# LSTM plus three-layer FFN: reordered input loads, x/Wx splits moved to other engines, new x-projection pacing, and each chunk's last output step moved into the next chunk

A Trainium2 kernel in raw Bass, reviewed for correctness before it was run.

## The reference

~~~python
import numpy as np
import jax
import jax.numpy as jnp
def _softmax(x, axis=-1):
    return jax.nn.softmax(x, axis=axis)
def _gelu(x):
    return jax.nn.gelu(x, approximate=True)
def _silu(x):
    return jax.nn.silu(x)
def _sigmoid(x):
    return jax.nn.sigmoid(x)
def _layernorm(x, axis=-1, eps=1e-05):
    m = jnp.mean(x, axis=axis, keepdims=True)
    v = jnp.var(x, axis=axis, keepdims=True)
    return (x - m) / jnp.sqrt(v + eps)
def _scatter_add(tgt, idx, src, axis=0):
    return tgt.at[idx].add(src)
def _segment_sum(src, seg, n):
    return jax.ops.segment_sum(src, seg, n)
kernel_name = 'mk_adaln_ffn_d1_seqx_r4_59272d'
def setup_inputs(seed: int=0):
    np.random.seed(seed)
    _w = jnp.asarray
    def _rec_inputs():
        import jax
        import jax.numpy as jnp
        _rk = jax.random.key(seed)
        x = -0.000125 + 0.9999 * jax.random.normal(jax.random.fold_in(_rk, 1), (32, 64, 256), jnp.float32)
        _lenS = 64 - jax.random.randint(jax.random.fold_in(_rk, 7), (32,), 0, max(1, 64 // 4) + 1, jnp.int32)
        _lenS2 = 64 - jax.random.randint(jax.random.fold_in(_rk, 8), (32,), 0, max(1, 64 // 4) + 1, jnp.int32)
        cond_1024 = -0.00493535 + 1.00056 * jax.random.normal(jax.random.fold_in(_rk, 11), (32, 256), jnp.float32)
        return (x, cond_1024)
    x, cond_1024 = _rec_inputs()
    def _L0_cond_setup():
        import jax, jax.numpy as jnp
        import numpy as np
        import math
        N, T, D, H = (64, 128, 256, 256)
        def lstm_forward(x, h0, Wx, Wh, b):
            Hd = h0.shape[1]
            xW = jnp.einsum('ntd,dg->ntg', x, Wx) + b
            c0 = jnp.zeros_like(h0)
            def step(carry, xw_t):
                prev_h, prev_c = carry
                a = xw_t + prev_h @ Wh
                i = jax.nn.sigmoid(a[:, :Hd])
                f = jax.nn.sigmoid(a[:, Hd:2 * Hd])
                o = jax.nn.sigmoid(a[:, 2 * Hd:3 * Hd])
                g = jnp.tanh(a[:, 3 * Hd:])
                next_c = f * prev_c + i * g
                next_h = o * jnp.tanh(next_c)
                return ((next_h, next_c), next_h)
            (_, _), hs = jax.lax.scan(step, (h0, c0), jnp.swapaxes(xW, 0, 1))
            return jnp.swapaxes(hs, 0, 1)
        key = jax.random.key(seed)
        k1, k2, k3, k4 = jax.random.split(key, 4)
        x = jax.random.normal(k1, (N, T, D), dtype=jnp.float32)
        h0 = jax.random.normal(k2, (N, H), dtype=jnp.float32)
        Wx = jax.random.normal(k3, (D, 4 * H), dtype=jnp.float32) / math.sqrt(D)
        Wh = jax.random.normal(k4, (H, 4 * H), dtype=jnp.float32) / math.sqrt(H)
        b = jnp.zeros((4 * H,), dtype=jnp.float32)
        return {'x': x, 'h0': h0, 'Wx': Wx, 'Wh': Wh, 'b': b}
    _L0_cond_all = _L0_cond_setup()
    _L0_cond_in = {k: v for k, v in _L0_cond_all.items() if k in ('Wx', 'Wh', 'b')}
    del _L0_cond_all
    def _L0_ffn_setup():
        import jax, jax.numpy as jnp
        import numpy as np
        import math
        D_IN = 256
        FEATURES = (1024, 1024, 256)
        BATCH, SEQ = (8, 512)
        def _conn_dense(kernel_bool, x):
            w = jnp.where(kernel_bool, jnp.float32(1.0), jnp.float32(-1.0))
            return x @ w
        key = jax.random.key(seed)
        kx, kk0, kk1, kk2 = jax.random.split(key, 4)
        x = jax.random.normal(kx, (BATCH, SEQ, D_IN), dtype=jnp.float32)
        k0 = jax.random.randint(kk0, (2 * D_IN, FEATURES[0]), 0, 2).astype(jnp.bool_)
        k1 = jax.random.randint(kk1, (FEATURES[0], FEATURES[1]), 0, 2).astype(jnp.bool_)
        k2 = jax.random.randint(kk2, (FEATURES[1], FEATURES[2]), 0, 2).astype(jnp.bool_)
        s0 = jnp.asarray(1.0 / math.sqrt(2 * D_IN), dtype=jnp.float32)
        s1 = jnp.asarray(1.0 / math.sqrt(FEATURES[0]), dtype=jnp.float32)
        s2 = jnp.asarray(1.0 / math.sqrt(FEATURES[1]), dtype=jnp.float32)
        return {'x': x, 'k0': k0, 'k1': k1, 'k2': k2, 's0': s0, 's1': s1, 's2': s2}
    _L0_ffn_all = _L0_ffn_setup()
    _L0_ffn_in = {k: v for k, v in _L0_ffn_all.items() if k in ('k0', 'k1', 'k2', 's0', 's1', 's2')}
    del _L0_ffn_all
    return {'x': x, 'cond_1024': cond_1024, 'L0_cond_Wx': _L0_cond_in['Wx'], 'L0_cond_Wh': _L0_cond_in['Wh'], 'L0_cond_b': _L0_cond_in['b'], 'L0_ffn_k0': _L0_ffn_in['k0'], 'L0_ffn_k1': _L0_ffn_in['k1'], 'L0_ffn_k2': _L0_ffn_in['k2'], 'L0_ffn_s0': _L0_ffn_in['s0'], 'L0_ffn_s1': _L0_ffn_in['s1'], 'L0_ffn_s2': _L0_ffn_in['s2']}
def reference(x, cond_1024, L0_cond_Wx, L0_cond_Wh, L0_cond_b, L0_ffn_k0, L0_ffn_k1, L0_ffn_k2, L0_ffn_s0, L0_ffn_s1, L0_ffn_s2):
    import jax
    import jax.numpy as jnp
    def _L0_cond_ref(x, h0, Wx, Wh, b):
        import jax, jax.numpy as jnp
        import numpy as np
        import math
        N, T, D, H = (64, 128, 256, 256)
        def lstm_forward(x, h0, Wx, Wh, b):
            Hd = h0.shape[1]
            xW = jnp.einsum('ntd,dg->ntg', x, Wx) + b
            c0 = jnp.zeros_like(h0)
            def step(carry, xw_t):
                prev_h, prev_c = carry
                a = xw_t + prev_h @ Wh
                i = jax.nn.sigmoid(a[:, :Hd])
                f = jax.nn.sigmoid(a[:, Hd:2 * Hd])
                o = jax.nn.sigmoid(a[:, 2 * Hd:3 * Hd])
                g = jnp.tanh(a[:, 3 * Hd:])
                next_c = f * prev_c + i * g
                next_h = o * jnp.tanh(next_c)
                return ((next_h, next_c), next_h)
            (_, _), hs = jax.lax.scan(step, (h0, c0), jnp.swapaxes(xW, 0, 1))
            return jnp.swapaxes(hs, 0, 1)
        return lstm_forward(x, h0, Wx, Wh, b)
    def _L0_ffn_ref(x, k0, k1, k2, s0, s1, s2):
        import jax, jax.numpy as jnp
        import numpy as np
        import math
        D_IN = 256
        FEATURES = (1024, 1024, 256)
        BATCH, SEQ = (8, 512)
        def _conn_dense(kernel_bool, x):
            w = jnp.where(kernel_bool, jnp.float32(1.0), jnp.float32(-1.0))
            return x @ w
        h = jnp.concatenate([x, -x], axis=-1)
        h = s0 * _conn_dense(k0, h)
        h = jax.nn.relu(h) * 2
        h = s1 * _conn_dense(k1, h)
        h = jax.nn.relu(h) * 2
        h = s2 * _conn_dense(k2, h)
        return h
    x = x + _L0_ffn_ref(_L0_cond_ref(x, cond_1024, L0_cond_Wx, L0_cond_Wh, L0_cond_b), L0_ffn_k0, L0_ffn_k1, L0_ffn_k2, L0_ffn_s0, L0_ffn_s1, L0_ffn_s2)
    return x
_drawn_inputs = setup_inputs
def setup_inputs(seed=0):
    import zlib
    import numpy as np
    out = dict(_drawn_inputs(seed))
    spreads = {'L0_cond_b': (0.0, 0.1)}
    factors = {}
    for name, (base, spread) in spreads.items():
        noise = np.random.default_rng([zlib.crc32(name.encode()), seed]).standard_normal(out[name].shape)
        drawn = base * np.exp(spread * noise) if base else spread * noise
        out[name] = jnp.asarray(drawn.astype(out[name].dtype))
    for name, factor in factors.items():
        out[name] = (out[name] * factor).astype(out[name].dtype)
    return out
~~~

## The kernel before

This version passed the check below.

~~~python
import concourse.bass as bass
from concourse import mybir
from contextlib import ExitStack
F32 = mybir.dt.float32
F32R = mybir.dt.float32r
F16 = mybir.dt.float16
I32 = mybir.dt.int32
U32 = mybir.dt.uint32
U8 = mybir.dt.uint8
ALU = mybir.AluOpType
ACT = mybir.ActivationFunctionType
AX = mybir.AxisListType
P = 128
B = 32
T = 64
NJ = 8
NQ = 4
RING = 13
NWK = 3
NH2 = 2
HS = 1024.0
US_PER_MM_F32 = 0.222
US_PER_MM_F32R = 0.216
class Engine:
    def __init__(self, names, owner):
        self.owner = owner
        self.items = []
        self.names = names
        self.counts = {}
    def put(self, fn, waits=(), name=None, step=1):
        if name is not None:
            role = name[0]
            assert self.owner.setdefault(role, self) is self, role
            self.counts[role] = self.counts.get(role, 0) + step
            assert name not in self.names, name
            self.names[name] = (role, self.counts[role])
        self.items.append((fn, tuple(waits), name, step))
    def emit(self, eng, sems):
        seen = {}
        for fn, waits, name, step in self.items:
            for w in waits:
                role, value = self.names[w]
                if seen.get(role, 0) < value:
                    seen[role] = value
                    eng.wait_ge(sems[role], value)
            ins = fn(eng)
            if name is not None:
                ins.then_inc(sems[name[0]], step)
def lstm_ffn(nc, x0_d, xa_d, xc_d, xr_d, h0_d, wx_d, wh_d, b_d, k0_d, k1_d, k2_d, s_d, out_d):
    ctx = ExitStack()
    with ctx:
        def sb(name, shape, dt):
            return ctx.enter_context(nc.sbuf_tensor(name, shape, dt))
        def pb(name):
            return ctx.enter_context(nc.psum_tensor(name, [P, 512], F32))
        x0 = sb("x0", [P, 2, 128], F32)
        xs_ = sb("xs", [P, 2, 2, 2, 512], F32R)
        wxs = sb("wxs", [P, 2, NJ, 2, 128], F32R)
        h0 = sb("h0", [P, 2, 128], F32)
        w16 = sb("w16", [P, 2, NJ, 2, 128], F16)
        bias = sb("bias", [P, NJ], F32)
        sv = sb("sv", [P, 3], F32)
        sc = sb("sc", [P, 16], F32)
        sc2 = sb("sc2", [P, 2], F32)
        mx = sb("mx", [P, 4], F32)
        sci = sb("sci", [P, 8], I32)
        w0 = sb("w0", [P, 2, 1024], F32R)
        w1 = sb("w1", [P, 8, 1024], F32R)
        w2 = sb("w2", [P, 8, 256], F32R)
        h1 = sb("h1", [P, 8, 2, 512], F32R)
        h2 = sb("h2", [P, NH2, 2, 512], F32R)
        xw = sb("xw", [P, RING, NJ, 128], F32)
        wx = xw[:, 5:7].rearrange("p s (j k) c -> p (s j) k c", k=2)
        xraw = [xw[:, 7 + i].rearrange("p (k a) c -> p k (a c)", k=2) for i in range(2)]
        wh = xw[:, 11:13].rearrange("p s (j k) c -> p (s j) k c", k=2)
        hq = sb("hq", [P, 2, 2, 16, B], F32R)
        h32 = sb("h32", [P, 16, 2, B], F32)
        h16 = sb("h16", [P, 2, 2, 2, B], F16)
        sT = sb("sT", [P, NJ, B], F32)
        aT = sb("aT", [P, NJ, B], F32)
        tT = sb("tT", [P, NJ * B], F32)
        rT = sb("rT", [P, 2, 512], F32)
        biasS = sb("biasS", [P, NJ], F32)
        warm = sb("warm", [P, NJ], F32)
        oP = sb("oP", [P, 2, B], F32)
        vT = sb("vT", [P, 2 * B], F32)
        uT = sb("uT", [P, 2 * B], F32)
        cD = sb("cD", [P, 2 * B], F32)
        tC = sb("tC", [P, 2, B], F32)
        y = sb("y", [P, 2, 512], F32)
        G = [pb("G0"), pb("G1"), pb("G2")]
        ACC = [pb("ACC0"), pb("ACC1")]
        WK = [pb(f"WK{i}") for i in range(NWK)]
        k0w = xw[:, 10].rearrange("p (k h a) c -> p k h (a c)", k=2, h=2).bitcast(U32)
        k1w = xw[:, 9, 0:4].rearrange("p (k a) c -> p k (a c)", k=2).bitcast(U32)
        k2w = xw[:, 9, 4:8].rearrange("p j c -> p (j c)").bitcast(U32)
        k0 = k0w.bitcast(U8)
        k1 = k1w.bitcast(U8)
        k2 = k2w.bitcast(U8)
        names, owner = {}, {}
        pe, act, dve, pool, sp = (Engine(names, owner) for _ in range(5))
        def load(queue, name, dst, src, waits=()):
            queue.put(lambda e, d=dst, s=src: e.dma_start(d, s), waits, name, 16)
        xraw += [y[:, :, :], y[:, :, 0:384]]
        XN = [512, 512, 512, 384]
        for g in range(4):
            load(sp if g % 2 == 0 else act, ("dwh%d" % g, 0), wh[:, 2 * g:2 * g + 2], wh_d[:, 2 * g:2 * g + 2])
        load(act, ("dh0", 0), h0[:, :, 0:B], h0_d)
        load(act, ("db", 0), bias[:, :], b_d[:, :])
        load(sp, ("dx0", 0), x0[:, :, :], x0_d)
        for g in range(4):
            load(sp if g % 2 == 0 else act, ("dwx%d" % g, 0), wx[:, 2 * g:2 * g + 2], wx_d[:, 2 * g:2 * g + 2])
        load(act, ("ds", 0), sv[:, :], s_d[:, :])
        load(sp, ("dxa0", 0), xraw[0], xa_d[:, 0])
        load(sp, ("dk0", 0), k0w, k0_d)
        load(sp, ("dxa1", 0), xraw[1], xa_d[:, 1])
        load(sp, ("dk2", 0), k2w, k2_d)
        pool.put(lambda e: e.memset(h0[:, :, B:128], 0.0), (), ("h0z", 0))
        act.put(lambda e: e.activation(warm[:, :], bias[:, :], ACT.Tanh), [("db", 0)])
        for g in range(4):
            dve.put(lambda e, g=g: e.tensor_reduce(mx[:, g:g + 1], wh[:, 2 * g:2 * g + 2].rearrange("p a b c -> p (a b c)"),
                                                   op=ALU.max, axis=AX.X, apply_absolute_value=True),
                    [("dwh%d" % g, 0)], ("mx", g))
        dve.put(lambda e: e.tensor_reduce(sc[:, 2:3], mx[:, :], op=ALU.max, axis=AX.X), [("mx", 3)], ("mx", 4))
        pool.put(lambda e: e.partition_all_reduce(sc[:, 3:4], sc[:, 2:3], P, bass.bass_isa.ReduceOp.max),
                 [("mx", 4)], ("amx", 0))
        dve.put(lambda e: e.tensor_scalar(sci[:, 0:1], sc[:, 3:4].bitcast(I32), 0x7F800000, None, ALU.bitwise_and),
                [("amx", 0)], ("sc", 0))
        dve.put(lambda e: e.tensor_scalar(sci[:, 1:2], sci[:, 0:1], float(60 << 23), None, ALU.max),
                [("sc", 0)], ("sc", 1))
        for n, (mul, add) in enumerate(((-1.0, 267 << 23), (-1.0, 277 << 23), (1.0, -(24 << 23)))):
            dve.put(lambda e, n=n, mul=mul, add=add: e.tensor_scalar(sci[:, 2 + n:3 + n], sci[:, 1:2], mul,
                                                                     float(add), ALU.mult, ALU.add),
                    [("sc", 1)], ("sc", 2 + n))
        dve.put(lambda e: e.tensor_scalar(sc2[:, :], sci[:, 2:4].bitcast(F32), 2.0, None, ALU.mult), [("sc", 3)],
                ("sc", 5))
        scale, scale2 = sci[:, 2:3].bitcast(F32), sc2[:, 0:1]
        gain, gain2 = sci[:, 3:4].bitcast(F32), sc2[:, 1:2]
        flat = "p a b c -> p (a b c)"
        for i in range(4):
            src = wh[:, 2 * i:2 * i + 2].rearrange(flat)
            hi = w16[:, 0, 2 * i:2 * i + 2].rearrange(flat)
            s = scale2 if i == 0 else scale
            act.put(lambda e, o=hi, s_=src, k=s: e.activation(o, s_, ACT.Copy, scale=k),
                    [("sc", 5), ("dwh%d" % i, 0)], ("whi", i))
        def w_lo(i):
            src = wh[:, 2 * i:2 * i + 2].rearrange(flat)
            hi = w16[:, 0, 2 * i:2 * i + 2].rearrange(flat)
            lo = w16[:, 1, 2 * i:2 * i + 2].rearrange(flat)
            s = scale2 if i == 0 else scale
            dve.put(lambda e, o=lo, s_=src, k=s, h=hi: e.scalar_tensor_tensor(o, s_, k, h, ALU.mult, ALU.subtract),
                    [("whi", i)], ("wlo", i))
        dve.put(lambda e: e.tensor_scalar(biasS[:, 0:2], bias[:, 0:2], gain2, None, ALU.mult), [("sc", 5), ("db", 0)], None)
        dve.put(lambda e: e.tensor_scalar(biasS[:, 2:8], bias[:, 2:8], gain, None, ALU.mult), [("db", 0)],
                ("bs", 0))
        for g in range(4):
            w_lo(g)
        for g in range(4):
            src = wx[:, 2 * g:2 * g + 2].rearrange(flat)
            hi, lo = (wxs[:, part, 2 * g:2 * g + 2].rearrange(flat) for part in range(2))
            if g < 2:
                act.put(lambda e, o=hi, s_=src: e.activation(o, s_, ACT.Copy), [("dwx%d" % g, 0)], ("wxhA", g))
            else:
                pool.put(lambda e, o=hi, s_=src: e.tensor_copy(o, s_), [("dwx%d" % g, 0)], ("wxhP", g))
            dve.put(lambda e, o=lo, s_=src, h=hi: e.tensor_tensor(o, s_, h.bitcast(F32), ALU.subtract),
                    [("wxhA" if g < 2 else "wxhP", g)], ("wxl", g))
        def x_hi(i):
            hi = xs_[:, i % 2, 0, :, 0:XN[i]]
            free = [("XT", i - 2, NJ - 1)] if i >= 2 else []
            act.put(lambda e: e.activation(hi, xraw[i], ACT.Copy), [("dxa%d" % i, 0)] + free, ("xh", i))
        def x_lo(i):
            hi, lo = (xs_[:, i % 2, part, :, 0:XN[i]] for part in range(2))
            pool.put(lambda e: e.tensor_tensor(lo, xraw[i], hi.bitcast(F32), ALU.subtract), [("xh", i)], ("xl", i))
        def x_lo_first(k):
            hi, lo = (xs_[:, 0, part, k, :] for part in range(2))
            dve.put(lambda e: e.tensor_tensor(lo, xraw[0][:, k], hi.bitcast(F32), ALU.subtract), [("xh", 0)],
                    ("xlD", k))
        def x_split(i):
            x_hi(i)
            x_lo(i)
        def load_half(e):
            half_gain.append(e.alloc_register("half_gain"))
            return e.reg_load(half_gain[0], sci[0:1, 4:5])
        half_gain = []
        dve.put(lambda e: e.tensor_scalar(sc[:, 5:8], sv[:, 0:3], 0.0, 2.0, ALU.is_ge, ALU.mult),
                [("ds", 0)], ("sg", 0))
        dve.put(lambda e: e.tensor_scalar(sc[:, 8:11], sc[:, 5:8], -1.0, None, ALU.add), [("sg", 0)], ("sg", 1))
        dve.put(lambda e: e.tensor_scalar(sc[:, 11:14], sc[:, 8:11], -1.0, None, ALU.mult), [("sg", 1)], ("sg", 2))
        dve.put(lambda e: e.tensor_scalar(sc[:, 5:8], sc[:, 8:11], 2.0, None, ALU.mult), [("sg", 1)], ("sg", 3))
        dve.put(lambda e: e.tensor_tensor(sc[:, 14:16], sv[:, 0:2], sc[:, 5:7], ALU.mult), [("sg", 3)], ("sg", 4))
        dve.put(lambda e: e.tensor_tensor(sc[:, 14:15], sc[:, 14:15], sc[:, 15:16], ALU.mult), [("sg", 4)],
                ("sg", 5))
        dve.put(lambda e: e.scalar_tensor_tensor(sc[:, 15:16], sc[:, 14:15], 2.0 / HS, sv[:, 2:3], ALU.mult,
                                                 ALU.mult), [("sg", 5)], ("sg", 6))
        SG = [sc[:, 8 + i:9 + i] for i in range(2)]
        NSG = [sc[:, 11 + i:12 + i] for i in range(2)]
        SG2 = [sc[:, 5 + i:6 + i] for i in range(2)]
        FAC = sc[:, 15:16]
        def w0_first(k):
            tmp = h1[:, k].rearrange("p a c -> p (a c)")
            act.put(lambda e: e.activation(tmp, k0[:, k, 1], ACT.Copy, scale=NSG[0]), [("dk0", 0), ("sg", 3)],
                    ("w0t", k))
        def w0_part(n):
            k, c = n // 4, 256 * (n % 4)
            tmp = h1[:, k].rearrange("p a c -> p (a c)")[:, c:c + 256]
            dve.put(lambda e: e.scalar_tensor_tensor(w0[:, k, c:c + 256], k0[:, k, 0, c:c + 256], SG[0],
                                                     tmp.bitcast(F32), ALU.mult, ALU.add),
                    [("w0t", k), ("dk0", 0)], ("w0", n))
        def w1_part(k):
            pool.put(lambda e: e.tensor_scalar(w1[:, k], k1[:, k % 2], SG2[1], NSG[1], ALU.mult, ALU.add),
                     [("dk1_%d" % (k % 2), k)], ("w1", k))
        def w2_part():
            pool.put(lambda e: e.tensor_scalar(w2[:, :, :].rearrange("p a b -> p (a b)"), k2, 2.0, -1.0, ALU.mult,
                                               ALU.add), [("dk2", 0)], ("w2", 0))
        for k in range(8):
            load(sp, ("dk1_%d" % (k % 2), k), k1w[:, k % 2], k1_d[:, k], [("w1", k - 2)] if k >= 2 else [])
        load(sp, ("dxa2", 0), xraw[2], xa_d[:, 2])
        load(sp, ("dxa3", 0), xraw[3], xc_d, [("xl", 2)])
        tiles = []
        def xev(c, half):
            return ("xevD", 0) if half == 1 else ("xevA", 0)
        def lo_of(layer, q, m):
            return (("loD%d" if q == 3 else "lo%d") % layer, q, m)
        def bank_free():
            n = len(tiles)
            return [tiles[n - NWK]["free"]] if n >= NWK else []
        def first_tile(half):
            bank = WK[len(tiles) % NWK]
            tiles.append({"free": xev(0, half)})
            xpart, hpart = [], []
            def mm(to, mi, w, m, need, first, last):
                out = bank[:, 128 * mi:128 * mi + 128]
                to.append(lambda: pe.put(lambda e: e.matmul(out, w, m, start=first, stop=last,
                                                            skip_group_check=True), need,
                                         ("X", half) if last else None))
            for mi in range(4):
                j = 4 * half + mi
                for k in range(2):
                    mm(xpart, mi, wx[:, j, k], x0[:, k], [("dx0", 0), ("dwx%d" % (j // 2), 0)],
                       False, k == 1 and mi == 3)
                    mm(hpart, mi, wh[:, j, k], h0[:, k], [("dwh%d" % (j // 2), 0), ("dh0", 0), ("h0z", 0)],
                       mi == 0 and k == 0, False)
            return hpart, xpart, {"kind": "x0", "half": half, "bank": bank}
        def x_tile(i, j):
            bank = WK[len(tiles) % NWK]
            waits = bank_free()
            tiles.append({"free": ("xev", i, j)})
            atoms = []
            for k in range(2):
                for wp, xp in ((0, 0), (0, 1), (1, 0)):
                    first, last = k == 0 and wp + xp == 0, k == 1 and wp == 1
                    need = (waits if first else []) + [("wxl", j // 2), ("xlD", k) if i == 0 else ("xl", i)]
                    atoms.append((US_PER_MM_F32R, need, lambda k=k, wp=wp, xp=xp, first=first, last=last, need=need:
                                  pe.put(lambda e: e.matmul(bank[:, 0:XN[i]], wxs[:, wp, j, k],
                                                            xs_[:, i % 2, xp, k, 0:XN[i]], start=first,
                                                            stop=last), need, ("XT", i, j) if last else None)))
            return atoms, {"kind": "x", "i": i, "j": j, "bank": bank}
        def layer_tile(q, layer, m):
            bank = WK[len(tiles) % NWK]
            waits = bank_free()
            tiles.append({"free": lo_of(layer, q, m) if q == 3 else ("r", q, layer, m)})
            atoms = []
            nk = 2 if layer == 0 else 8
            for k in range(nk):
                for part in range(2):
                    first, last = k == 0 and part == 0, k == nk - 1 and part == 1
                    if layer == 0:
                        w = w0[:, k, 128 * m:128 * m + 128]
                        x = hq[:, part, k].rearrange("p t b -> p (t b)")
                        need = [("hql", 16 * q + 15), ("w0", 7)]
                    else:
                        w = w1[:, k, 128 * m:128 * m + 128]
                        x = h1[:, k, part]
                        need = [lo_of(0, q, k), ("w1", k)]
                    atoms.append((US_PER_MM_F32R, (waits if first else []) + need, lambda w=w, x=x, first=first, last=last, need=need:
                                  pe.put(lambda e: e.matmul(bank[:, :], w, x, start=first, stop=last),
                                         (waits if first else []) + need,
                                         ("L%d" % layer, q, m) if last else None)))
            done = {"kind": "l", "q": q, "layer": layer, "m": m, "bank": bank}
            return atoms, done
        def out_tile(q, k):
            atoms = []
            for mo in range(2):
                for part in range(2):
                    last = k == 7 and part == 1
                    need = [lo_of(1, q, k), ("w2", 0)]
                    if k == 0 and q > 0:
                        need.append(("yz", q - 1, mo))
                    atoms.append((US_PER_MM_F32R, need, lambda mo=mo, part=part, last=last, need=need:
                                  pe.put(lambda e: e.matmul(ACC[mo][:, :], w2[:, k, 128 * mo:128 * mo + 128],
                                                            h2[:, k % NH2, part], start=k == 0 and part == 0,
                                                            stop=last), need,
                                         ("A", q, mo) if last else
                                         ("O", q, k) if mo == 1 and part == 1 else None)))
            done = {"kind": "o", "q": q} if k == 7 else None
            return atoms, done
        def x0_evac(d):
            half, bank = d["half"], d["bank"]
            for mi in range(4):
                j = 4 * half + mi
                waits = [("X", half), ("bs", 0)]
                out, src, b_ = xw[:, 0, j], bank[:, 128 * mi:128 * mi + 128], biasS[:, j:j + 1]
                k = gain2 if j < 2 else gain
                name = xev(0, half) if mi == 3 else None
                if half == 1:
                    dve.put(lambda e, out=out, src=src, b_=b_, k=k: e.tensor_scalar(out, src, k, b_, ALU.mult,
                                                                                    ALU.add), waits, name)
                else:
                    act.put(lambda e, out=out, src=src, b_=b_, k=k: e.activation(out, src, ACT.Identity, bias=b_,
                                                                                 scale=k), waits, name)
        def x_evac(d):
            i, j, bank = d["i"], d["j"], d["bank"]
            n = XN[i] // 128
            u = (4 * i + 1) % RING
            waits = [("XT", i, j), ("bs", 0)]
            if i == 1:
                waits += [("X", 1), ("wxl", 3), ("xlD", 1), ("xl", 1)]
            if i == 2:
                waits += [("wlo", 3), ("w2", 0), ("w1", 7), ("w0", 7)]
            if i == 3:
                waits.append(("a2", 11))
            k = gain2 if j < 2 else gain
            b_ = biasS[:, j:j + 1]
            act.put(lambda e: e.activation(xw[:, u:u + n, j], bank[:, 0:XN[i]].rearrange("p (u c) -> p u c", c=128),
                                           ACT.Identity, bias=b_, scale=k), waits, ("xev", i, j))
        def l_dst(d, part):
            return h1[:, d["m"], part] if d["layer"] == 0 else h2[:, d["m"] % NH2, part]
        def l_hi(d):
            q, layer, m = d["q"], d["layer"], d["m"]
            waits = [("L%d" % layer, q, m)]
            if layer == 0 and q > 0:
                waits.append(("L1", q - 1, 7))
            if layer == 1 and m >= NH2:
                waits.append(("O", q, m - NH2))
            if layer == 1 and q > 0 and m < NH2:
                waits.append(("O", q - 1, m + 8 - NH2) if m + 8 - NH2 < 7 else ("A", q - 1, 1))
            act.put(lambda e: e.activation(l_dst(d, 0), d["bank"][:, :], ACT.Relu), waits, ("hi%d" % layer, q, m))
        def l_lo_dve(d):
            layer = d["layer"]
            dve.put(lambda e: e.scalar_tensor_tensor(l_dst(d, 1), d["bank"][:, :], 0.0, l_dst(d, 0).bitcast(F32),
                                                     ALU.max, ALU.subtract),
                    [("hi%d" % layer, d["q"], d["m"])], lo_of(layer, d["q"], d["m"]))
        r_used = []
        def l_lo_pool(d):
            q, layer, m = d["q"], d["layer"], d["m"]
            r = rT[:, len(r_used) % 2]
            act.put(lambda e: e.activation(r, d["bank"][:, :], ACT.Relu), [x for x in r_used[-2:-1]], ("r", q, layer, m))
            r_used.append(lo_of(layer, q, m))
            pool.put(lambda e: e.tensor_tensor(l_dst(d, 1), r, l_dst(d, 0).bitcast(F32), ALU.subtract),
                     [("r", q, layer, m)], lo_of(layer, q, m))
        def y_in(q, mo):
            free = [("out%d" % mo, q - 1)] if q else [("xl", 3)]
            sp.put(lambda e: e.dma_start(y[:, mo], xr_d[q, mo]), free, ("in%d" % mo, q), 16)
        def y_out(q, mo):
            waits = [("A", q, mo), ("sg", 6)]
            name = ("yD" if q == 3 else "y", q, mo)
            if q < 3:
                r = rT[:, len(r_used) % 2]
                act.put(lambda e: e.activation(r, ACC[mo][:, :], ACT.Copy, scale=FAC), waits + r_used[-2:-1],
                        ("yz", q, mo))
                r_used.append(name)
                pool.put(lambda e: e.tensor_tensor(y[:, mo], y[:, mo], r, ALU.add), [("yz", q, mo), ("in%d" % mo, q)],
                         name)
            else:
                dve.put(lambda e: e.scalar_tensor_tensor(y[:, mo], ACC[mo][:, :], FAC, y[:, mo], ALU.mult, ALU.add),
                        waits + [("in%d" % mo, q)], name)
            sp.put(lambda e: e.dma_start(out_d[q, mo], y[:, mo]), [name], ("out%d" % mo, q), 16)
            if q < 3:
                y_in(q + 1, mo)
        def run(spec):
            if spec[0] == "x":
                return x_tile(*spec[1:])
            if spec[0] == "l":
                return layer_tile(*spec[1:])
            return out_tile(*spec[1:])
        def chunk_specs(q):
            s = [("l", q, 0, m) for m in range(8)]
            for m in range(8):
                s.append(("l", q, 1, m))
                if m >= 1:
                    s.append(("o", q, m - 1))
            s.append(("o", q, 7))
            return s
        x_specs = [("x", i, j) for i in range(4) for j in range(NJ)]
        def flow(specs):
            for spec in specs:
                atoms, done = run(spec)
                for n, (cost, need, go) in enumerate(atoms):
                    yield cost, need, go, (done if n == len(atoms) - 1 else None)
        def start_evac(d):
            if d["kind"] == "x":
                x_evac(d)
            elif d["kind"] == "l":
                l_hi(d)
                if d["q"] == 3:
                    l_lo_dve(d)
                else:
                    l_lo_pool(d)
            else:
                y_out(d["q"], 0)
                y_out(d["q"], 1)
        first = [first_tile(half) for half in range(2)]
        for part in range(2):
            for f in first:
                for go in f[part]:
                    go()
        x0_evac(first[0][2])
        x0_evac(first[1][2])
        act.put(load_half, [("sc", 4)])
        GROUPS = ((0, 4), (4, 6), (6, 8))
        def lstm_pe(t):
            if t == 0:
                return
            s = (t - 1) % 2
            for g, (j0, j1) in enumerate(GROUPS):
                for j in range(j0, j1):
                    out = G[g][:, 64 * (j - j0):64 * (j - j0) + 64]
                    for n, (part, k) in enumerate(((0, 0), (0, 1), (1, 0), (1, 1))):
                        need = [("hl", t - 1)] + ([("wlo", j // 2)] if t == 1 and part else
                                                  [("whi", j // 2)] if t == 1 else [])
                        pe.put(lambda e, j=j, part=part, k=k, n=n, out=out: e.matmul(
                            out, w16[:, part, j, k], h16[:, s, k].rearrange("p a b -> p (a b)"),
                            start=n == 0, stop=n == 3),
                            need, ("G%d" % g, t) if n == 3 and j == j1 - 1 else None)
        def lstm_gates(t):
            unit, tt = t // 4, t % 4
            xs = xw[:, unit % RING].rearrange("p j (t b) -> p j t b", t=4)[:, :, tt]
            i = (unit - 1) // 4
            x_there = [xev(0, 0), xev(0, 1)] if unit == 0 else [("xev", i, NJ - 1)]
            if t == 0:
                for g, (j0, j1) in enumerate(GROUPS):
                    act.put(lambda e, j0=j0, j1=j1: e.activation(
                        tT[:, B * j0:B * j1].rearrange("p (j b) -> p j b", b=B), xs[:, j0:j1], ACT.Tanh,
                        scale=half_gain[0]), [xev(0, 0), xev(0, 1)], ("t%d" % g, t))
                return
            def add(g, which):
                j0, j1 = GROUPS[g]
                v = G[g][:, 0:64 * (j1 - j0)].rearrange("p (j h b) -> p j h b", h=2, b=B)
                if which == "s":
                    dve.put(lambda e: e.tensor_tensor(sT[:, j0:j1], v[:, :, 1], xs[:, j0:j1], ALU.add),
                            [("G%d" % g, t)] + x_there, ("s%d" % g, t))
                else:
                    dve.put(lambda e: e.tensor_tensor(aT[:, j0:j1], v[:, :, 0], sT[:, j0:j1], ALU.add),
                            [("s%d" % g, t)], ("a%d" % g, t))
            for g, which in ((0, "s"), (1, "s"), (0, "a"), (1, "a"), (2, "s"), (2, "a")):
                add(g, which)
            for g, (j0, j1) in enumerate(GROUPS):
                act.put(lambda e, j0=j0, j1=j1: e.activation(
                    tT[:, B * j0:B * j1], aT[:, j0:j1].rearrange("p j b -> p (j b)"), ACT.Tanh,
                    scale=half_gain[0]), [("a%d" % g, t)], ("t%d" % g, t))
        def lstm_rest(t):
            lstm_gates(t)
            tg, ti, tf, to = (tT[:, 64 * i:64 * i + 64] for i in range(4))
            vout = cD if t == 0 else vT
            if t == 0:
                x_lo_first(0)
            dve.put(lambda e: e.scalar_tensor_tensor(vout[:, :], ti, 1.0, tg, ALU.add, ALU.mult),
                    [("t0", t)], ("D", t) if t == 0 else None)
            if t > 0:
                dve.put(lambda e: e.scalar_tensor_tensor(uT[:, :], tf, 1.0, cD[:, :], ALU.add, ALU.mult),
                        [("t1", t), ("D", t - 1)], ("U", t))
                dve.put(lambda e: e.scalar_tensor_tensor(cD[:, :], uT[:, :], 0.5, vT[:, :], ALU.mult, ALU.add),
                        [("U", t)], ("D", t))
            act.put(lambda e: e.activation(tC[:, :, :].rearrange("p j b -> p (j b)"), cD[:, :], ACT.Tanh, scale=0.5),
                    [("D", t)], ("tC", t))
            dve.put(lambda e: e.tensor_scalar(oP[:, :, :].rearrange("p j b -> p (j b)"), to, HS / 2, HS / 2,
                                              ALU.mult, ALU.add), [("t2", t)], ("oP", t))
            s = t % 2
            dve.put(lambda e: e.tensor_tensor(h16[:, s, :, 0], oP[:, :, :], tC[:, :, :], ALU.mult),
                    [("tC", t), ("oP", t)], None)
            dve.put(lambda e: e.tensor_tensor(h32[:, t % 16], oP[:, :, :], tC[:, :, :], ALU.mult),
                    [("hql", t - 16)] if t >= 16 else [], ("h32", t))
            dve.put(lambda e: e.tensor_tensor(h16[:, s, :, 1], h32[:, t % 16], h16[:, s, :, 0], ALU.subtract),
                    [("h32", t)], ("hl", t))
            q, tt = t // 16, t % 16
            pool_h.append(t)
        pool_h = []
        def split_states(limit):
            for _ in range(limit):
                if not pool_h or (pool_h[0] >= 16 and ("L0", pool_h[0] // 16 - 1, 7) not in names):
                    return
                t = pool_h.pop(0)
                q, tt = t // 16, t % 16
                waits = [("h32", t)] + ([("L0", q - 1, 7)] if q >= 1 else [])
                pool.put(lambda e, tt=tt: e.tensor_copy(hq[:, 0, :, tt], h32[:, tt]), waits, ("hqh", t))
                pool.put(lambda e, tt=tt: e.tensor_tensor(hq[:, 1, :, tt], h32[:, tt],
                                                          hq[:, 0, :, tt].bitcast(F32), ALU.subtract),
                         [("hqh", t)], ("hql", t))
        FFN_US = sum((4 if spec[0] == "o" or spec[2] == 0 else 16) * US_PER_MM_F32R for spec in chunk_specs(0))
        gen = flow(x_specs + [spec for q in range(4) for spec in chunk_specs(q)])
        held = None
        credit = 0.0
        x_hi(0)
        for t in range(T):
            lstm_pe(t)
            credit += 2 * 6 * US_PER_MM_F32R if t < 16 else FFN_US / 16
            ended = []
            if t == 0:
                lstm_rest(0)
                x_lo_first(1)
            while credit > 0.1:
                held = held or next(gen)
                cost, need, go, done = held
                if any(w not in names for w in need):
                    break
                go()
                held = None
                credit -= cost
                if done:
                    ended.append(done)
            if t > 0:
                lstm_rest(t)
            if t == 0:
                x_split(1)
                w0_first(0)
                w0_first(1)
            if 1 <= t < 9:
                w0_part(t - 1)
            split_states(2)
            for d in ended:
                start_evac(d)
            if t < 8:
                w1_part(t)
            if t == 5:
                x_split(2)
            if t == 8:
                w2_part()
            if t == 9:
                x_split(3)
                y_in(0, 0)
                y_in(0, 1)
        while True:
            held = held or next(gen, None)
            if held is None:
                break
            cost, need, go, done = held
            go()
            held = None
            if done:
                start_evac(done)
        for mo in range(2):
            sp.put(lambda e: e.nop(), [("out%d" % mo, 3)])
        roles = sorted({v[0] for v in names.values()})
        sems = {r: ctx.enter_context(nc.semaphore("s_" + r)) for r in roles}
        block = ctx.enter_context(nc.Block())
        @block.sync
        def _(eng):
            sp.emit(eng, sems)
        @block.scalar
        def _(eng):
            act.emit(eng, sems)
        @block.vector
        def _(eng):
            dve.emit(eng, sems)
        @block.gpsimd
        def _(eng):
            pool.emit(eng, sems)
        @block.tensor
        def _(eng):
            pe.emit(eng, sems)
def kernel(x, cond_1024, L0_cond_Wx, L0_cond_Wh, L0_cond_b, L0_ffn_k0, L0_ffn_k1, L0_ffn_k2, L0_ffn_s0, L0_ffn_s1,
           L0_ffn_s2):
    import numpy as np
    import concourse.bacc as bacc
    from concourse.bass_utils import run_bass_kernel_spmd as run
    def gate_order(w):
        return np.concatenate([w[..., 768:1024], w[..., 0:768]], axis=-1)
    def gate_tiles(w):
        return gate_order(np.asarray(w)).reshape(2, P, NJ, 128).transpose(1, 2, 0, 3)
    def bits(k):
        return np.ascontiguousarray(np.asarray(k)).view(np.uint32)
    x = np.asarray(x).reshape(B, T, 2, P).transpose(3, 2, 1, 0)
    a = {
        "x0": x[:, :, 0:4].reshape(P, 2, 128),
        "xa": x[:, :, 4:52].reshape(P, 2, 3, 512).transpose(0, 2, 1, 3),
        "xc": x[:, :, 52:64].reshape(P, 2, 384),
        "xr": x.reshape(P, 2, NQ, 512).transpose(2, 1, 0, 3),
        "h0": np.asarray(cond_1024).reshape(B, 2, P).transpose(2, 1, 0),
        "wx": gate_tiles(L0_cond_Wx),
        "wh": gate_tiles(L0_cond_Wh),
        "b": gate_order(np.asarray(L0_cond_b)).reshape(NJ, P).T,
        "k0": bits(L0_ffn_k0).reshape(2, 2, P, 256).transpose(2, 1, 0, 3),
        "k1": bits(L0_ffn_k1).reshape(8, P, 256).transpose(1, 0, 2),
        "k2": bits(L0_ffn_k2).reshape(8, P, 64).transpose(1, 0, 2),
        "s": np.broadcast_to(np.stack([np.asarray(L0_ffn_s0), np.asarray(L0_ffn_s1), np.asarray(L0_ffn_s2)]),
                             (P, 3)),
    }
    nc = bacc.Bacc("TRN2", target_bir_lowering=False, num_devices=1)
    arrays, args = {}, []
    for name, v in a.items():
        v = np.ascontiguousarray(v)
        arrays["in_" + name] = v
        args.append(nc.dram_tensor("in_" + name, v.shape, mybir.dt.from_np(v.dtype), kind="ExternalInput").ap())
    args.append(nc.dram_tensor("out_y", (NQ, 2, P, 512), F32, kind="ExternalOutput").ap())
    lstm_ffn(nc, *args)
    r = run(nc, [arrays], core_ids=[0])
    got = r.results[0]["out_y"]
    return np.ascontiguousarray(got.reshape(NQ, 2, P, 16, B).transpose(4, 0, 3, 1, 2).reshape(B, T, 256))
~~~

## The change

The change shortens the start-up and smooths the pipeline. Small loads and the sign-scale arithmetic come first, the first x block is loaded and split in two halves, and Act makes every high part of Wx while DVE and Pool make the low parts. The first x block's eight projection tiles run in steps 1 to 3, and later splits start earlier because `dxa2` is loaded up front. The last output matmuls of an FFN chunk are placed after the next chunk's layer-0 tiles, so the PE does not stall on the last hidden tile.

~~~diff
--- before.py
+++ after.py
@@ -102,22 +102,40 @@
         def load(queue, name, dst, src, waits=()):
             queue.put(lambda e, d=dst, s=src: e.dma_start(d, s), waits, name, 16)
         xraw += [y[:, :, :], y[:, :, 0:384]]
         XN = [512, 512, 512, 384]
-        for g in range(4):
-            load(sp if g % 2 == 0 else act, ("dwh%d" % g, 0), wh[:, 2 * g:2 * g + 2], wh_d[:, 2 * g:2 * g + 2])
+        load(act, ("db", 0), bias[:, :], b_d[:, :])
+        load(sp, ("dwh0", 0), wh[:, 0:2], wh_d[:, 0:2])
         load(act, ("dh0", 0), h0[:, :, 0:B], h0_d)
-        load(act, ("db", 0), bias[:, :], b_d[:, :])
+        load(act, ("dwh1", 0), wh[:, 2:4], wh_d[:, 2:4])
+        load(sp, ("dwh2", 0), wh[:, 4:6], wh_d[:, 4:6])
+        load(act, ("dwh3", 0), wh[:, 6:8], wh_d[:, 6:8])
+        load(sp, ("ds", 0), sv[:, :], s_d[:, :])
         load(sp, ("dx0", 0), x0[:, :, :], x0_d)
         for g in range(4):
             load(sp if g % 2 == 0 else act, ("dwx%d" % g, 0), wx[:, 2 * g:2 * g + 2], wx_d[:, 2 * g:2 * g + 2])
-        load(act, ("ds", 0), sv[:, :], s_d[:, :])
-        load(sp, ("dxa0", 0), xraw[0], xa_d[:, 0])
+        for k in range(2):
+            load(sp, ("dxa0_%d" % k, 0), xraw[0][:, k], xa_d[:, 0, k])
         load(sp, ("dk0", 0), k0w, k0_d)
         load(sp, ("dxa1", 0), xraw[1], xa_d[:, 1])
+        load(sp, ("dxa2", 0), xraw[2], xa_d[:, 2])
         load(sp, ("dk2", 0), k2w, k2_d)
         pool.put(lambda e: e.memset(h0[:, :, B:128], 0.0), (), ("h0z", 0))
         act.put(lambda e: e.activation(warm[:, :], bias[:, :], ACT.Tanh), [("db", 0)])
+        dve.put(lambda e: e.tensor_scalar(sc[:, 5:8], sv[:, 0:3], 0.0, 2.0, ALU.is_ge, ALU.mult),
+                [("ds", 0)], ("sg", 0))
+        dve.put(lambda e: e.tensor_scalar(sc[:, 8:11], sc[:, 5:8], -1.0, None, ALU.add), [("sg", 0)], ("sg", 1))
+        dve.put(lambda e: e.tensor_scalar(sc[:, 11:14], sc[:, 8:11], -1.0, None, ALU.mult), [("sg", 1)], ("sg", 2))
+        dve.put(lambda e: e.tensor_scalar(sc[:, 5:8], sc[:, 8:11], 2.0, None, ALU.mult), [("sg", 1)], ("sg", 3))
+        dve.put(lambda e: e.tensor_tensor(sc[:, 14:16], sv[:, 0:2], sc[:, 5:7], ALU.mult), [("sg", 3)], ("sg", 4))
+        dve.put(lambda e: e.tensor_tensor(sc[:, 14:15], sc[:, 14:15], sc[:, 15:16], ALU.mult), [("sg", 4)],
+                ("sg", 5))
+        dve.put(lambda e: e.scalar_tensor_tensor(sc[:, 15:16], sc[:, 14:15], 2.0 / HS, sv[:, 2:3], ALU.mult,
+                                                 ALU.mult), [("sg", 5)], ("sg", 6))
+        SG = [sc[:, 8 + i:9 + i] for i in range(2)]
+        NSG = [sc[:, 11 + i:12 + i] for i in range(2)]
+        SG2 = [sc[:, 5 + i:6 + i] for i in range(2)]
+        FAC = sc[:, 15:16]
         for g in range(4):
             dve.put(lambda e, g=g: e.tensor_reduce(mx[:, g:g + 1], wh[:, 2 * g:2 * g + 2].rearrange("p a b c -> p (a b c)"),
                                                    op=ALU.max, axis=AX.X, apply_absolute_value=True),
                     [("dwh%d" % g, 0)], ("mx", g))
@@ -154,49 +172,37 @@
         dve.put(lambda e: e.tensor_scalar(biasS[:, 2:8], bias[:, 2:8], gain, None, ALU.mult), [("db", 0)],
                 ("bs", 0))
         for g in range(4):
             w_lo(g)
-        for g in range(4):
+        def wx_split(g, queue):
             src = wx[:, 2 * g:2 * g + 2].rearrange(flat)
             hi, lo = (wxs[:, part, 2 * g:2 * g + 2].rearrange(flat) for part in range(2))
-            if g < 2:
-                act.put(lambda e, o=hi, s_=src: e.activation(o, s_, ACT.Copy), [("dwx%d" % g, 0)], ("wxhA", g))
-            else:
-                pool.put(lambda e, o=hi, s_=src: e.tensor_copy(o, s_), [("dwx%d" % g, 0)], ("wxhP", g))
-            dve.put(lambda e, o=lo, s_=src, h=hi: e.tensor_tensor(o, s_, h.bitcast(F32), ALU.subtract),
-                    [("wxhA" if g < 2 else "wxhP", g)], ("wxl", g))
+            act.put(lambda e: e.activation(hi, src, ACT.Copy), [("dwx%d" % g, 0)], ("wxh", g))
+            queue.put(lambda e: e.tensor_tensor(lo, src, hi.bitcast(F32), ALU.subtract), [("wxh", g)],
+                      wxl(g))
+        def wxl(g):
+            return ("wxlD" if g == 0 else "wxl", g)
+        def xl(i, k):
+            return ("xlD", 0) if i == 0 and k == 0 else ("xl", i)
+        def x_first(k, queue):
+            hi, lo = (xs_[:, 0, part, k, :] for part in range(2))
+            act.put(lambda e: e.activation(hi, xraw[0][:, k], ACT.Copy), [("dxa0_%d" % k, 0)], ("xh0", k))
+            queue.put(lambda e: e.tensor_tensor(lo, xraw[0][:, k], hi.bitcast(F32), ALU.subtract), [("xh0", k)],
+                      xl(0, k))
         def x_hi(i):
             hi = xs_[:, i % 2, 0, :, 0:XN[i]]
             free = [("XT", i - 2, NJ - 1)] if i >= 2 else []
             act.put(lambda e: e.activation(hi, xraw[i], ACT.Copy), [("dxa%d" % i, 0)] + free, ("xh", i))
         def x_lo(i):
             hi, lo = (xs_[:, i % 2, part, :, 0:XN[i]] for part in range(2))
             pool.put(lambda e: e.tensor_tensor(lo, xraw[i], hi.bitcast(F32), ALU.subtract), [("xh", i)], ("xl", i))
-        def x_lo_first(k):
-            hi, lo = (xs_[:, 0, part, k, :] for part in range(2))
-            dve.put(lambda e: e.tensor_tensor(lo, xraw[0][:, k], hi.bitcast(F32), ALU.subtract), [("xh", 0)],
-                    ("xlD", k))
         def x_split(i):
             x_hi(i)
             x_lo(i)
         def load_half(e):
             half_gain.append(e.alloc_register("half_gain"))
             return e.reg_load(half_gain[0], sci[0:1, 4:5])
         half_gain = []
-        dve.put(lambda e: e.tensor_scalar(sc[:, 5:8], sv[:, 0:3], 0.0, 2.0, ALU.is_ge, ALU.mult),
-                [("ds", 0)], ("sg", 0))
-        dve.put(lambda e: e.tensor_scalar(sc[:, 8:11], sc[:, 5:8], -1.0, None, ALU.add), [("sg", 0)], ("sg", 1))
-        dve.put(lambda e: e.tensor_scalar(sc[:, 11:14], sc[:, 8:11], -1.0, None, ALU.mult), [("sg", 1)], ("sg", 2))
-        dve.put(lambda e: e.tensor_scalar(sc[:, 5:8], sc[:, 8:11], 2.0, None, ALU.mult), [("sg", 1)], ("sg", 3))
-        dve.put(lambda e: e.tensor_tensor(sc[:, 14:16], sv[:, 0:2], sc[:, 5:7], ALU.mult), [("sg", 3)], ("sg", 4))
-        dve.put(lambda e: e.tensor_tensor(sc[:, 14:15], sc[:, 14:15], sc[:, 15:16], ALU.mult), [("sg", 4)],
-                ("sg", 5))
-        dve.put(lambda e: e.scalar_tensor_tensor(sc[:, 15:16], sc[:, 14:15], 2.0 / HS, sv[:, 2:3], ALU.mult,
-                                                 ALU.mult), [("sg", 5)], ("sg", 6))
-        SG = [sc[:, 8 + i:9 + i] for i in range(2)]
-        NSG = [sc[:, 11 + i:12 + i] for i in range(2)]
-        SG2 = [sc[:, 5 + i:6 + i] for i in range(2)]
-        FAC = sc[:, 15:16]
         def w0_first(k):
             tmp = h1[:, k].rearrange("p a c -> p (a c)")
             act.put(lambda e: e.activation(tmp, k0[:, k, 1], ACT.Copy, scale=NSG[0]), [("dk0", 0), ("sg", 3)],
                     ("w0t", k))
@@ -213,9 +219,8 @@
             pool.put(lambda e: e.tensor_scalar(w2[:, :, :].rearrange("p a b -> p (a b)"), k2, 2.0, -1.0, ALU.mult,
                                                ALU.add), [("dk2", 0)], ("w2", 0))
         for k in range(8):
             load(sp, ("dk1_%d" % (k % 2), k), k1w[:, k % 2], k1_d[:, k], [("w1", k - 2)] if k >= 2 else [])
-        load(sp, ("dxa2", 0), xraw[2], xa_d[:, 2])
         load(sp, ("dxa3", 0), xraw[3], xc_d, [("xl", 2)])
         tiles = []
         def xev(c, half):
             return ("xevD", 0) if half == 1 else ("xevA", 0)
@@ -248,9 +253,9 @@
             atoms = []
             for k in range(2):
                 for wp, xp in ((0, 0), (0, 1), (1, 0)):
                     first, last = k == 0 and wp + xp == 0, k == 1 and wp == 1
-                    need = (waits if first else []) + [("wxl", j // 2), ("xlD", k) if i == 0 else ("xl", i)]
+                    need = (waits if first else []) + [wxl(j // 2), xl(i, k)]
                     atoms.append((US_PER_MM_F32R, need, lambda k=k, wp=wp, xp=xp, first=first, last=last, need=need:
                                   pe.put(lambda e: e.matmul(bank[:, 0:XN[i]], wxs[:, wp, j, k],
                                                             xs_[:, i % 2, xp, k, 0:XN[i]], start=first,
                                                             stop=last), need, ("XT", i, j) if last else None)))
@@ -313,9 +318,9 @@
             n = XN[i] // 128
             u = (4 * i + 1) % RING
             waits = [("XT", i, j), ("bs", 0)]
             if i == 1:
-                waits += [("X", 1), ("wxl", 3), ("xlD", 1), ("xl", 1)]
+                waits += [("X", 1), ("wxlD", 0), ("wxl", 3), ("xlD", 0), ("xl", 1)]
             if i == 2:
                 waits += [("wlo", 3), ("w2", 0), ("w1", 7), ("w0", 7)]
             if i == 3:
                 waits.append(("a2", 11))
@@ -378,10 +383,11 @@
             for m in range(8):
                 s.append(("l", q, 1, m))
                 if m >= 1:
                     s.append(("o", q, m - 1))
-            s.append(("o", q, 7))
-            return s
+            if q > 0:
+                s.insert(8, ("o", q - 1, 7))
+            return s + ([("o", q, 7)] if q == 3 else [])
         x_specs = [("x", i, j) for i in range(4) for j in range(NJ)]
         def flow(specs):
             for spec in specs:
                 atoms, done = run(spec)
@@ -398,8 +404,9 @@
                     l_lo_pool(d)
             else:
                 y_out(d["q"], 0)
                 y_out(d["q"], 1)
+        wx_split(0, dve)
         first = [first_tile(half) for half in range(2)]
         for part in range(2):
             for f in first:
                 for go in f[part]:
@@ -425,14 +432,14 @@
         def lstm_gates(t):
             unit, tt = t // 4, t % 4
             xs = xw[:, unit % RING].rearrange("p j (t b) -> p j t b", t=4)[:, :, tt]
             i = (unit - 1) // 4
-            x_there = [xev(0, 0), xev(0, 1)] if unit == 0 else [("xev", i, NJ - 1)]
+            x_there = [("xevA", 0), ("xevD", 0)] if unit == 0 else [("xev", i, NJ - 1)]
             if t == 0:
                 for g, (j0, j1) in enumerate(GROUPS):
                     act.put(lambda e, j0=j0, j1=j1: e.activation(
                         tT[:, B * j0:B * j1].rearrange("p (j b) -> p j b", b=B), xs[:, j0:j1], ACT.Tanh,
-                        scale=half_gain[0]), [xev(0, 0), xev(0, 1)], ("t%d" % g, t))
+                        scale=half_gain[0]), [("xevA", 0), ("xevD", 0)], ("t%d" % g, t))
                 return
             def add(g, which):
                 j0, j1 = GROUPS[g]
                 v = G[g][:, 0:64 * (j1 - j0)].rearrange("p (j h b) -> p j h b", h=2, b=B)
@@ -451,10 +458,8 @@
         def lstm_rest(t):
             lstm_gates(t)
             tg, ti, tf, to = (tT[:, 64 * i:64 * i + 64] for i in range(4))
             vout = cD if t == 0 else vT
-            if t == 0:
-                x_lo_first(0)
             dve.put(lambda e: e.scalar_tensor_tensor(vout[:, :], ti, 1.0, tg, ALU.add, ALU.mult),
                     [("t0", t)], ("D", t) if t == 0 else None)
             if t > 0:
                 dve.put(lambda e: e.scalar_tensor_tensor(uT[:, :], tf, 1.0, cD[:, :], ALU.add, ALU.mult),
@@ -485,20 +490,23 @@
                 pool.put(lambda e, tt=tt: e.tensor_copy(hq[:, 0, :, tt], h32[:, tt]), waits, ("hqh", t))
                 pool.put(lambda e, tt=tt: e.tensor_tensor(hq[:, 1, :, tt], h32[:, tt],
                                                           hq[:, 0, :, tt].bitcast(F32), ALU.subtract),
                          [("hqh", t)], ("hql", t))
-        FFN_US = sum((4 if spec[0] == "o" or spec[2] == 0 else 16) * US_PER_MM_F32R for spec in chunk_specs(0))
+        FFN_US = sum((4 if spec[0] == "o" or spec[2] == 0 else 16) * US_PER_MM_F32R for spec in chunk_specs(1))
         gen = flow(x_specs + [spec for q in range(4) for spec in chunk_specs(q)])
         held = None
         credit = 0.0
-        x_hi(0)
         for t in range(T):
             lstm_pe(t)
-            credit += 2 * 6 * US_PER_MM_F32R if t < 16 else FFN_US / 16
+            if t == 0:
+                credit = 0.0
+            elif t < 4:
+                credit += NJ * 6 * US_PER_MM_F32R / 3
+            elif t < 16:
+                credit += 2 * 6 * US_PER_MM_F32R
+            else:
+                credit += FFN_US / 16
             ended = []
-            if t == 0:
-                lstm_rest(0)
-                x_lo_first(1)
             while credit > 0.1:
                 held = held or next(gen)
                 cost, need, go, done = held
                 if any(w not in names for w in need):
@@ -507,26 +515,29 @@
                 held = None
                 credit -= cost
                 if done:
                     ended.append(done)
-            if t > 0:
-                lstm_rest(t)
+            lstm_rest(t)
             if t == 0:
+                x_first(0, dve)
+                x_first(1, pool)
+                for g in range(1, 4):
+                    wx_split(g, pool)
                 x_split(1)
-                w0_first(0)
-                w0_first(1)
             if 1 <= t < 9:
+                if t % 4 == 1:
+                    w0_first(t // 4)
                 w0_part(t - 1)
             split_states(2)
             for d in ended:
                 start_evac(d)
             if t < 8:
                 w1_part(t)
-            if t == 5:
+            if t == 4:
                 x_split(2)
+            if t == 6:
+                w2_part()
             if t == 8:
-                w2_part()
-            if t == 9:
                 x_split(3)
                 y_in(0, 0)
                 y_in(0, 1)
         while True:
~~~

## The check

The check is the build for the chip, then a run in the instruction-level simulator with its race detector on. The run must end, and the outputs must be finite and agree with the reference within bounds. The ways it can end:

A. it passes
B. a data race: two accesses to the same memory (SBUF, PSUM or DRAM) that nothing orders, a PSUM bank conflict among them
C. a semaphore race: a wait that different increments can meet, or an increment or clear that is not ordered with a wait and can change what the wait sees
D. deadlock or hang: instructions wait on each other for ever, whether the build finds the cycle, the simulator stops, or the run times out
E. NaN or inf turns up in an output or on the way
F. wrong values: finite, but they differ from the reference by more than the check allows
G. a read of memory that was never written or still holds another tile's data, or an access out of bounds
H. the build refuses the kernel: no space, an operand or instruction that the hardware rules do not allow, or a check of the builder such as low-precision accumulation
I. the chip stops the program with an error

## The review, before the run

**Aliased ring slots (highest risk).** `xw` slots 5–6 hold `wx`, 7–8 `xraw[0:2]`, 9 `k1`/`k2`, 10 `k0`, 11–12 `wh`.
- `x_evac` for i=1 overwrites slots 5–8 and waits `("X", 1), ("wxlD", 0), ("wxl", 3), ("xlD", 0), ("xl", 1)`.
  - `wx` readers: PE is covered by X 1. Act's `wxh` 0–3 and the four low subtractions are covered by wxlD 0 and wxl≥3.
  - `xraw[0]`: half 0 is covered by xlD 0. Half 1 is xl count 1, and `("xl", 1)` is count 2, so both it and `xraw[1]` are covered.
- i=2 overwrites slots 9–12 and waits wlo 3, w2 0, w1 7, w0 7. `w0_first(1)` moved to t=5, and w0 parts 4–7 wait on it, so w0 7 covers Act's last `k0` read. `wh` on PE is covered by X 1, already waited at i=1.
- i=3 writes slots 0–2 and waits a2 11, which follows the last DVE read of units 0–2.

**Pacing and deadlock.** Step 0 gives no credit; steps 1–3 give 16 matmuls each.
- t=1: (0,0), (0,1) and 4 matmuls of (0,2).
- t=2: 14 matmuls, then (0,5) stops because `xev(0,2)` is not yet named; 2 credits carry.
- t=3: exactly 18, ending (0,7).
- So XT 0 7 is on PE before `x_hi(2)` at t=4, and xev 0 7 exists before `lstm_gates(4)`.
- From t=4 there are two tiles a step: (1,7) at t=7, before `x_hi(3)` at t=8; (2,0) at t=8, its evacuation after `w0_part(7)`; (3,7) at t=15.
- Apart from prequeued SP loads, every wait names something put earlier. Those loads are also safe: dk1_7 needs w1 5 (t=5), and dxa3 needs xl 2 (t=4), both before t=8.

**Moved output step.** Chunk 0 uses 188 of 192 matmuls; the four left carry over because hql 31 is missing.
- t=32 and t=33 run three layer-0 tiles each, limited by `NWK`. t=34 runs the last two, then `("o", 0, 7)`, then four L1 matmuls. Chunks 1 and 2 repeat this.
- L0(2,7) is named at t=50, so `split_states(2)` drains states 48–63 by t=63 and hql 63 exists for the tail.
- h2 reuse: L1(q,0) waits O q-1 6 and L1(q,1) waits `("A", q - 1, 1)`. Both precede it on PE.
- ACC reuse: o(q,0) waits `("yz", q-1, mo)`, named at t=34 and needed at t=37.
- h1 reuse: layer-0 `l_hi` still waits L1 q-1 7.
- `rT`: `yz` joins the ring of two through `r_used[-2:-1]`; its preceding users are lo(0,q,6) and lo(0,q,7), both already on Pool.

**Semaphores.** Each role has one owner: xlD and wxlD on DVE, xl and wxl on Pool, xh0 and wxh on Act. The halves of the first x load use separate semaphores, `dxa0_0` and `dxa0_1`. dk1_0 and dk1_1 keep one DMA in flight each. No reference remains to `("xh", 0)`, `("xlD", 1)` or `("wxl", 0)`.

**y as staging.** dxa2 is y's first writer. dxa3 waits xl 2 and y_in waits xl 3, each after Act's high read.

**Scalars.** `w1_part` names only its DMA, but Pool waited h32 0 in `split_states`, and DVE issues that after all sg work. `w0_first` waits sg 3.

**xs buffers.** `x_hi(2)` and `x_hi(3)` wait XT 0 7 and XT 1 7; the low parts follow through xh. PE's per-atom needs use `xl(i, k)` and `wxl(j // 2)`, which match the writers.

**PSUM.** Eight banks as before. WK0 and WK1 are reused after xevA and xevD; later tiles wait on the evacuation three tiles back.

**Shapes and numerics.** `xraw[0][:, k]` and `xa_d[:, 0, k]` are both [128, 512]. The arithmetic is the same; only the engines differ, in forms already used. h0's padding is still zeroed and waited for.

**Least trusted place:** the alias wait list in `x_evac`, whose readers span PE, Act, DVE and Pool. It closes.

A 91%, B 3%, C 1%, D 2%, E 0.5%, F 1%, G 0.5%, H 0.7%, I 0.3%.

Forecast: A.

## The result

The version passed the check.

## An earlier try

An earlier version of this change failed with a semaphore race:

~~~text
SemaphoreRace: Activation (I-151) waits for semaphore $132 s_dxa0 >= 16, which can be met by SP (I-58) (incremented it to 16) and also by SP (I-59) (incremented it to 32): on hardware the wait may pass after either.
~~~

From that version to this one:

~~~diff
--- before.py
+++ after.py
@@ -114,7 +114,7 @@
         for g in range(4):
             load(sp if g % 2 == 0 else act, ("dwx%d" % g, 0), wx[:, 2 * g:2 * g + 2], wx_d[:, 2 * g:2 * g + 2])
         for k in range(2):
-            load(sp, ("dxa0", k), xraw[0][:, k], xa_d[:, 0, k])
+            load(sp, ("dxa0_%d" % k, 0), xraw[0][:, k], xa_d[:, 0, k])
         load(sp, ("dk0", 0), k0w, k0_d)
         load(sp, ("dxa1", 0), xraw[1], xa_d[:, 1])
         load(sp, ("dxa2", 0), xraw[2], xa_d[:, 2])
@@ -185,7 +185,7 @@
             return ("xlD", 0) if i == 0 and k == 0 else ("xl", i)
         def x_first(k, queue):
             hi, lo = (xs_[:, 0, part, k, :] for part in range(2))
-            act.put(lambda e: e.activation(hi, xraw[0][:, k], ACT.Copy), [("dxa0", k)], ("xh0", k))
+            act.put(lambda e: e.activation(hi, xraw[0][:, k], ACT.Copy), [("dxa0_%d" % k, 0)], ("xh0", k))
             queue.put(lambda e: e.tensor_tensor(lo, xraw[0][:, k], hi.bitcast(F32), ALU.subtract), [("xh0", k)],
                       xl(0, k))
         def x_hi(i):
~~~

## Which parts matter

Each of these was run through the same check:

- the change without its part at lines 217 to 317 (from `load(sp, ("dxa2", 0), xraw[2], xa_d[:, 2])`) of the kernel before: was refused by the build ("AssertionError: ('dxa2', 0) /   line 607, in kernel: lstm_ffn(nc, *args) /   line 223, in lstm_ffn: load(sp, ("dxa2", 0), xraw[2], xa_d[:, 2])")

## Why

The earlier try decides one place. It named the two half loads `("dxa0", k)`. `Engine.put` takes the role from `name[0]`, and `emit` waits with `eng.wait_ge(sems[role], value)`. Both loads therefore raised `s_dxa0`, to 16 and then to 32, with both in flight on SP. The tool reported that Activation's wait for 16 "can be met by SP (I-58) ... and also by SP (I-59)".

The Trainium skill's page on DMA bandwidth and descriptors gives the reason. A DMA's 16 is a sum over engines that finish independently, so a second transfer's early completions can fill the first one's count. The passing version uses `("dxa0_%d" % k, 0)`: one role and one DMA in flight for each half. Those names are the whole difference between the two versions.

**Ring slots used as staging.** `x_evac` for i=1 writes slots 5 to 8, where `wx`, `xraw[0]` and `xraw[1]` lie.
- Its list is `("X", 1), ("wxlD", 0), ("wxl", 3), ("xlD", 0), ("xl", 1)`.
- `wxl` counts 1, 2, 3 for g = 1, 2, 3 on Pool. `wxlD` covers g = 0 on DVE.
- `xl` counts 1 for half 1 of block 0 and 2 for block 1, so `("xl", 1)` covers both.
- Each low part waits for Act's high part, so Act's reads are covered too.
- Dropping `("wxlD", 0)` or `("xlD", 0)` would remove the direct wait for a DVE reader (not run).

For i=2 the kernel writes slots 9 to 12. `("w0", 7)` still covers Act's read of `k0`, because `w0_first(1)` at t=5 comes before the parts that wait for it.

**The load of block 2.** `dxa2` moved up and its old line went. The run without the part at lines 217 to 317 kept the old line, and the build stopped at `assert name not in self.names, name`. That part also holds the new `need` in `x_tile` and the new list in `x_evac`. The assertion came first, so the run says nothing about them. By the code, the old lists name `("xlD", 1)`, and the old `need` also names `("wxl", 0)`. No instruction carries those names any more, so a lookup in `self.names` would fail (not run).

**Pacing.** Steps 1 to 3 have 16 matmuls of credit each.
- Step 2 uses 14, because tile (0,5) needs `("xev", 0, 2)`, which is not yet named.
- Step 3 uses 18 and ends with (0,7).
- `("xev", 0, 7)` is thus put at the end of t=3, before `lstm_gates(4)`. `("XT", 0, 7)` is put before `x_hi(2)` at t=4.
- Two tiles a step follow, so (2,0) ends at t=8, where `w0_part(7)` is put before its evacuation.

**The moved output step.** `s.insert(8, ("o", q - 1, 7))` puts the last output matmuls of a chunk after the next chunk's layer-0 tiles.
- The old contents of h2 are kept by `("O", q - 1, m + 8 - NH2) if m + 8 - NH2 < 7 else ("A", q - 1, 1)`. On PE both come before the layer-1 tile that needs them.
- ACC is kept by `need.append(("yz", q - 1, mo))`. For q=1, `yz` is named at t=34 and needed at t=37.
- Inserting the step at the end of the next chunk would put it behind that chunk's `("o", q, 0)`, which needs `yz` of the chunk before. The loop would stall on the missing name (not run).

The pass shows that the whole order holds in the simulator. No run shows that any single wait is needed; the earlier try shows that the `dxa0` pair cannot share one semaphore while Activation waits for 16 on it with both loads in flight. It does not show that the change is faster either.

## On a chip

The run on a chip is open: the Trainium skill's page on VectorE perf modes says a Vector read right after a Vector write with no semaphore between them can be stale on silicon. The code leaves the writes of `vT` and `h16[:, s, :, 0]` unnamed, but another Vector instruction and a wait on it stand before the read, and that page reports one Vector instruction in between as enough in the cases it measured. Nothing shown runs this kernel on a chip.

## The review in hindsight

The forecast was right. The step that decided it was counting each role's increments against the alias lists, above all "Half 1 is xl count 1, and `("xl", 1)` is count 2". With it went the check that the half loads use separate semaphores, which is exactly where the earlier try failed. The credit count for steps 1 to 3 was also worked out with numbers and closes.

There is a small flaw. On `rT` the review says the preceding users of `yz` are "lo(0,q,6) and lo(0,q,7)". That holds for q = 1 and 2. In chunk 3 the layer-0 tiles go through `l_lo_dve`, which neither uses `rT` nor appends to `r_used`. There the preceding users are the layer-1 low parts of chunk 2 for m = 6 and 7. The branch `if d["q"] == 3` in `start_evac` shows it. The slice `r_used[-2:-1]` picks the right entry in both cases, so the conclusion stands.

## What to carry to other kernels

When one load is split into several DMAs, give each one in flight its own semaphore: here a wait for the first of two loads on one semaphore was a race even on one queue, and separate names ended it. When a load or a split moves, search for every name it carried. In the run without one part of the change, a line left behind at the old place stopped the build with a duplicate name.
